# A change to a kernel

A Trainium2 kernel in raw Bass. Each change is traced through the code before it is run; then its result is given, and at the end why.

## The inputs

From the reference program:

~~~python
kernel_name = 'mk_recurrent_d1_jaxref_r2_63b9a3'
_drawn_inputs = setup_inputs
def setup_inputs(seed: int=0):
    np.random.seed(seed)
    _w = jnp.asarray
    def _L0_attn_setup():
        import jax, jax.numpy as jnp
        import numpy as np
        import math
        B, L, D, N = (8, 2048, 512, 16)
        key = jax.random.key(seed)
        k1, k2, k3, k4, k5, k6 = jax.random.split(key, 6)
        return {'x': jax.random.normal(k1, (B, L, D), dtype=jnp.float32), 'delta': jax.random.normal(k2, (D, N, 1), dtype=jnp.float32), 'alpha': jax.random.normal(k3, (D, N, 1), dtype=jnp.float32), 'beta': jax.random.normal(k4, (D, N, 1), dtype=jnp.float32), 'gamma': jax.random.normal(k5, (D, N), dtype=jnp.float32), 'omega': jax.random.normal(k6, (D,), dtype=jnp.float32)}
    _L0_attn_in = _L0_attn_setup()
    def _L0_ffn_setup():
        import jax, jax.numpy as jnp
        import numpy as np
        D_MODEL = 512
        NUM_EXPERTS = 8
        TOP_K = 2
        key = jax.random.key(seed)
        ks = jax.random.split(key, 5)
        scale = 1.0 / np.sqrt(D_MODEL)
        x = jax.random.normal(ks[0], (4, 1024, D_MODEL), dtype=jnp.float32)
        We = jax.random.uniform(ks[1], (NUM_EXPERTS, D_MODEL, D_MODEL), jnp.float32, -scale, scale)
        be = jax.random.uniform(ks[2], (NUM_EXPERTS, D_MODEL), jnp.float32, -scale, scale)
        Wg = jax.random.uniform(ks[3], (NUM_EXPERTS, D_MODEL), jnp.float32, -scale, scale)
        bg = jax.random.uniform(ks[4], (NUM_EXPERTS,), jnp.float32, -scale, scale)
        return {'x': x, 'We': We, 'be': be, 'Wg': Wg, 'bg': bg}
    _L0_ffn_in = _L0_ffn_setup()
    _d = {'L0_attn_x': _L0_attn_in['x'], 'L0_attn_delta': _L0_attn_in['delta'], 'L0_attn_alpha': _L0_attn_in['alpha'], 'L0_attn_beta': _L0_attn_in['beta'], 'L0_attn_gamma': _L0_attn_in['gamma'], 'L0_attn_omega': _L0_attn_in['omega'], 'L0_ffn_We': _L0_ffn_in['We'], 'L0_ffn_be': _L0_ffn_in['be'], 'L0_ffn_Wg': _L0_ffn_in['Wg'], 'L0_ffn_bg': _L0_ffn_in['bg']}
    _x0 = _d['L0_attn_x']
    _d['L0_attn_x'] = jax.random.normal(jax.random.fold_in(jax.random.key(seed), 1), (2, 4096, 512), dtype=_x0.dtype)
    del _x0
    return _d
def setup_inputs(seed=0):
    import zlib
    import numpy as np
    out = dict(_drawn_inputs(seed))
    spreads = {}
    factors = {'L0_ffn_be': 4.592}
    for name, (base, spread) in spreads.items():
        noise = np.random.default_rng([zlib.crc32(name.encode()), seed]).standard_normal(out[name].shape)
        drawn = base * np.exp(spread * noise) if base else spread * noise
        out[name] = jnp.asarray(drawn.astype(out[name].dtype))
    for name, factor in factors.items():
        out[name] = (out[name] * factor).astype(out[name].dtype)
    return out
~~~

## The kernel

This version passes the check below. Parts that the changes do not touch are left out, as marked.

~~~python
import concourse.bass as bass
from concourse import mybir
from contextlib import ExitStack
P = 128
D = 512
NB = 2
NT = 64
TPB = NT // NB
NS = 16
GC = P // NS
NG = D // GC
NQ = 4
GPQ = NG // NQ
NE = 8
NPAIR = NE * (NE - 1) // 2
MIN_ROUNDS = NT // 4
MAX_ROUNDS = -(-((NT * P + NPAIR * (P - 1)) // P) // 4)
NX = 4 * MAX_ROUNDS + 4
TF = 8
XS = 1024.0
TAPS_AT = 5
EPS = 1e-5
C_ID, C_TRI, C_MASK, C_DESC, C_PAIR, C_DA, C_DB, C_ONE, C_E0, C_E1, C_IOTA = (
    0, 128, 256, 264, 272, 300, 328, 356, 357, 358, 359)
NCST = 360
def program(nc, x, delta, alpha, beta, gamma, omega, weT, be, wgT, bg, cst, tok, out):
    f32, i32, bf16, f16 = mybir.dt.float32, mybir.dt.int32, mybir.dt.bfloat16, mybir.dt.float16
    ALU, ACT, AX = mybir.AluOpType, mybir.ActivationFunctionType, mybir.AxisListType
    with ExitStack() as ctx:
        def sb(name, shape, dt=f32):
            return ctx.enter_context(nc.sbuf_tensor(name, shape, dt))
        def sem(name):
            return ctx.enter_context(nc.semaphore(name))
        kr = nc.dram_tensor("kr", [D, 2 * P], f32, kind="Internal").ap()
        s_dram = nc.dram_tensor("s_rows", [NT * P, D], f32, kind="Internal").ap()
        table = nc.dram_tensor("slot_table", [NX * P, TF], f32, kind="Internal").ap()
        x_rows = x.rearrange("b l d -> (b l) d")
        out_rows = out.rearrange("b l d -> (b l) d")
        XN = sb("XN", [P, NQ, NT, P])
        R = sb("R", [P, NG, P])
        Tb = sb("Tb", [P, 2, GC, P])
        Xg = sb("Xg", [P, 2, GC, NT])
        Rg = sb("Rg", [P, 4, P])
        V = sb("V", [P, 2, 2, P])
        rhs2 = sb("rhs2", [P, 2, GC, NT])
        SC = sb("SC", [P, 2, NB, TPB + 1])
        maskcq = sb("maskcq", [P, NG, GC])
        C = sb("C", [P, NCST])
        tri16 = sb("tri16", [P, P], bf16)
        ones16 = sb("ones16", [P, P], bf16)
        wg = sb("wg", [P, NQ, NE])
        bgs = sb("bgs", [P, NE])
        om8 = sb("om8", [GC, NG])
        wmax = sb("wmax", [P, 4 * NE])
        scl = sb("scl", [P, 4])
        small = sb("small", [P, 14, NG])
        PW, SG, QP = small[:, 0:4], small[:, 4:6], small[:, 6:14]
        SLF = small[:, 12]
        ra = small[:, 0:8]
        pr28 = small[:, 8:12].rearrange("p a b -> p (a b)")[:, 0:8 * NPAIR].rearrange("p (a r) -> p a r", r=NPAIR)
        RT = sb("RT", [P, NPAIR * NT])
        CNT = sb("CNT", [P, NPAIR, NT], bf16)
        RB = sb("RB", [P, 1344])
        TOK = sb("TOK", [P, NT, TF])
        SLOT = sb("SLOT", [P, NT], i32)
        AB = sb("AB", [P, 2])
        EO = sb("EO", [1, P], i32)
# ... lines 68 to 71 left out
        carrier = sb("carrier", [1, 1])
        xnb = [m[:, u].rearrange("p a b -> p (a b)") for u in range(2) for m in (rhs2, Xg)]
        xnT = [RT[:, u * D:(u + 1) * D] for u in range(2)]
        cmask = RT[:, 2 * D:3 * D].rearrange("p (g d) -> p g d", d=GC)
        LG = RT[:, 0:D].rearrange("p (t e) -> p t e", e=NE)
        LQ = RT[:, D:2 * D].rearrange("p (t e) -> p t e", e=NE)
        LR = RT[:, 2 * D:3 * D].rearrange("p (t e) -> p t e", e=NE)
        SCAN = RT[:, :].rearrange("p (r t) -> p r t", t=NT)
        tab0 = CNT[:, :, :].rearrange("p r t -> p (r t)")[:, 0:2 * NX * TF].bitcast(f32)
        kS = [RB[0:GC, u * D:(u + 1) * D].rearrange("p (g j) -> p g j", g=4) for u in range(2)]
        cmg = RT[:, 3 * D:3 * D + 8 * GC].rearrange("p (u g d) -> p u g d", u=2, d=GC)
        OH = RB[:, 0:NPAIR * NT // 2].bitcast(bf16).rearrange("p (t r) -> p t r", r=NPAIR)
        TMP = RB[:, NPAIR * NT // 2:NPAIR * NT // 2 + NPAIR * 16].rearrange("p (t r) -> p t r", r=NPAIR)
# ... lines 85 to 89 left out
        lgS = [CNTf[0:NE, D:D + 2 * P], RB[0:NE, 2 * D:2 * D + 2 * P]]
        W16 = XN[:, 0:2].rearrange("p q t d -> p (q t d)").bitcast(f16).rearrange(
            "p (e f c h) -> p e f c h", e=NE, f=2, c=NQ)
        def lanes(memory, *counts):
            at = [memory[:, i * D:(i + 1) * D] for i in range(sum(counts))]
            return [at[sum(counts[:k]):sum(counts[:k + 1])] for k in range(len(counts))]
        early = XN[:, 2].rearrange("p t d -> p (t d)")
        BE = early[:, 0:NE * D].rearrange("p (e h) -> p e h", e=NE)
        xg, xm, xmT = lanes(early[:, NE * D:], 4, 2, 2)
        xmT = [m.bitcast(f16).rearrange("p (f k) -> p f k", f=2) for m in xmT]
        sg, og = lanes(R[:, NG // 2:].rearrange("p g j -> p (g j)"), 4, 4)
        wch = [Rg[:, :, :].rearrange("p k j -> p (k j)"), CNTf[:, 0:D]]
        stage = R[:, 0:NQ * D // P].rearrange("p g j -> p (g j)").rearrange("p (c h) -> p c h", c=NQ)
        spread = RT[:, 3 * D + 64:3 * D + 64 + P]
        ba, bb = lanes(Tb[:, :, :, :].rearrange("p u c j -> p (u c j)"), 2, 2)
        tt, = lanes(Xg[:, :, :, :].rearrange("p u c t -> p (u c t)"), 2)
        gg, = lanes(rhs2[:, :, :, :].rearrange("p u c t -> p (u c t)"), 2)
        TB = RT[:, 0:NX * TF].rearrange("p (i f) -> p i f", f=TF)
        bank = [ctx.enter_context(nc.psum_tensor(f"bank{i}", [P, D], f32)) for i in range(8)]
        pLG = bank[6][:, :].rearrange("p (t e) -> p t e", e=NE)
        s_const, s_be, s_tab = sem("s_const"), sem("s_be"), sem("s_tab")
        sc_zero = sem("sc_zero")
        tk_ready = sem("tk_ready")
        kz_out = sem("kz_out")
        lg_ev, lg_done = sem("lg_ev"), sem("lg_done")
        w_in, w_free = [sem("w_in0"), sem("w_in1")], sem("w_free")
        wm_ready, wm_done, scl_ready = sem("wm_ready"), sem("wm_done"), sem("scl_ready")
        hi_ready, lo_ready, xhi_ready, xlo_ready = sem("hi_ready"), sem("lo_ready"), sem("xhi_ready"), sem("xlo_ready")
        st_in = [sem("st_in0"), sem("st_in1")]
        s_sig = sem("s_sig")
        z_ready = sem("z_ready")
        cm_ready, pk_done, ks_ev, ks_om = sem("cm_ready"), sem("pk_done"), sem("ks_ev"), sem("ks_om")
        ks_out = [sem("ks_out0"), sem("ks_out1")]
        x_in = [sem(f"x_in{k}") for k in range(4)]
        st_ready, sd_ready, xn_norm = sem("st_ready"), sem("sd_ready"), sem("xn_norm")
        xn_placed, xT_done, xT_ev, gate_done = sem("xn_placed"), sem("xT_done"), sem("xT_ev"), sem("gate_done")
        rg_ready, xg_ready, vt_done, v_ev = sem("rg_ready"), sem("xg_ready"), sem("vt_done"), sem("v_ev")
        s1_done, s_ext, rhs2_ready = sem("s1_done"), sem("s_ext"), sem("rhs2_ready")
        t_in = [sem("t_in0"), sem("t_in1")]
        t_done, s2_done, o_ev = sem("t_done"), sem("s2_done"), sem("o_ev")
        s_out = [sem(f"s_out{q}") for q in range(NQ)]
        lg_read, m_ready, e_ready, oh_ready = sem("lg_read"), sem("m_ready"), sem("e_ready"), sem("oh_ready")
# ... lines 132 to 138 left out
        t_ready, g_ready, o_ready = sem("t_ready"), sem("g_ready"), sem("o_ready")
        block = ctx.enter_context(nc.Block())
        def col(c, n=1):
            return C[:, c:c + n]
        def need(eng, semaphore, value):
            if not isinstance(value, int) or value > 0:
                eng.wait_ge(semaphore, value)
        def experts_of(eng, n):
            both = eng.value_load(EO[0:1, bass.ds(n, 1)], min_val=0, max_val=NE * NE - 1)
            return both // NE, both % NE
        def each_round(eng, body):
            last = eng.value_load(last_round[0:1, 0:1], min_val=MIN_ROUNDS - 1, max_val=MAX_ROUNDS - 1)
            looped(eng, 0, MIN_ROUNDS, body)
            with eng.Fori(MIN_ROUNDS, MAX_ROUNDS) as i:
                with eng.If(i <= last):
                    body(i)
            return last
        def looped(eng, lo, hi, body, peel=1):
            for i in range(lo, lo + peel):
                body(i)
            if hi > lo + peel:
                with eng.Fori(lo + peel, hi) as i:
                    body(i)
        @block.sync
        def _(sp):
            x_tiles = x_rows.rearrange("(t p) (q d) -> p t q d", p=P, q=NQ)
            def tiles(i):
                for k in range(4):
                    need(sp, x_in[k], i * 16)
                    sp.dma_start(XN[:, :, bass.ds(i * 4 + k, 1), :].rearrange("p q o d -> p q (o d)"),
                                 x_tiles[:, bass.ds(i * 4 + k, 1)].rearrange("p o q d -> p (o q) d")
                                 ).then_inc(x_in[k], 16)
            tiles(0)
            sp.dma_start(C[:], cst).then_inc(s_const, 16)
            for k, a in enumerate((delta, alpha, beta, gamma)):
                sp.dma_start(PW[:, k, :], a).then_inc(s_const, 16)
            sp.dma_start(om8[:], omega).then_inc(s_const, 16)
            sp.dma_start(wg[:], wgT).then_inc(s_const, 16)
# ... lines 177 to 185 left out
            def chunks(i):
                for u in range(2):
                    need(sp, w_free, i * 2 + (u - 1))
                    sp.dma_start(wch[u].rearrange("p (o h) -> p o h", o=1), we_rows[:, bass.ds(i * 2 + u, 1), :]
                                 ).then_inc(w_in[u], 16)
            def load(i):
                tiles(i)
                chunks(i - 1)
# ... lines 194 to 196 left out
            for u in range(2):
                sp.wait_ge(ks_out[u], 16 * 8)
            kr_t = bass.AP(kr.tensor, 0, [[1, P], [2 * P, D], [1, P]])
            def blocks(i):
                for r in range(2):
                    g = i * 2 + r
                    need(sp, t_done, g - 1)
                    sp.dma_start(Tb[:, r], kr_t[:, bass.ds(g * GC, GC), :]).then_inc(t_in[r], 16)
            s_view = s_dram.rearrange("(t p) d -> p t d", p=P)
            def store_s(q, j):
                sp.wait_ge(o_ev, GPQ * (q + 1))
                sp.dma_start(s_view[:, bass.ds(j * 8, 8), q * P:(q + 1) * P], XN[:, q, bass.ds(j * 8, 8), :]
                             ).then_inc(s_out[q], 16)
            looped(sp, 0, 8, blocks)
            def half_expert(e, r):
                need(sp, lo_ready, e * 4 + (2 * r - 2))
                sp.dma_start(stage[:, 2 * r:2 * r + 2], weT[:, 2 * r:2 * r + 2, bass.ds(e, 1), :]
                             .rearrange("p c o h -> p c (o h)")).then_inc(st_in[r], 16)
            def quarter(q, m, stored):
                for r in range(2):
                    blocks(m * 2 + (GPQ // 2 * q + r))
                    if q > 1 and not (isinstance(m, int) and q == 3 and m == 3 and r == 1):
                        half_expert(m + (4 * (q - 2) + r), 1 - r)
                    for j in stored[r]:
                        store_s(q - 1, j)
# ... lines 222 to 235 left out
        def _(pool):
            G_ = nc.gpsimd
            G_.memset(V[:], 0.0)
            G_.memset(tab0, 0.0)
            pool.drain()
            G_.memset(tab0.rearrange("p (i f) -> p i f", f=TF)[:, :, 0:2].bitcast(i32), NT * P).then_inc(z_ready, 1)
            G_.memset(R[:, :, P - 1:P], 1.0)
            pool.wait_ge(s_const, 16 * 9)
            pool.wait_ge(s_sig, 1)
            G_.tensor_copy(tri16[:], col(C_TRI, P))
            G_.tensor_tensor(PW[:, 0], SG[:, 0], SG[:, 1], ALU.mult)
            G_.tensor_tensor(PW[:, 1], SG[:, 0], PW[:, 2], ALU.mult)
            G_.tensor_scalar(PW[:, 3], PW[:, 3], NS ** -0.5, None, ALU.mult)
            pool.drain()
            G_.tensor_scalar(QP[:, 0], PW[:, 0], -1.0, 1.0, ALU.mult, ALU.add)
            G_.tensor_tensor(PW[:, 2], PW[:, 3], PW[:, 1], ALU.mult)
            pool.drain()
            G_.tensor_tensor(PW[:, 3], PW[:, 2], QP[:, 0], ALU.mult)
            for k in range(7):
                w = 1 << k
                G_.tensor_tensor(R[:, :, P - 2 * w:P - w], R[:, :, P - w:P],
                                 QP[:, k].unsqueeze(2).to_broadcast([P, NG, w]), ALU.mult)
                G_.tensor_tensor(QP[:, k + 1], QP[:, k], QP[:, k], ALU.mult)
                pool.drain()
            mask = col(C_MASK, GC).unsqueeze(1).to_broadcast([P, NG, GC])
            G_.tensor_tensor(cmask, mask, PW[:, 2].unsqueeze(2).to_broadcast([P, NG, GC]), ALU.mult)
            G_.tensor_tensor(maskcq[:], mask, PW[:, 3].unsqueeze(2).to_broadcast([P, NG, GC]), ALU.mult)
            pool.drain()
            def cm(u, j):
                G_.tensor_copy(cmg[:, u], cmask[:, bass.ds(j * 4, 4), :]).then_inc(cm_ready, 1)
            cm(0, 0)
            cm(1, 1)
            kr_g = kr.rearrange("(g d) j -> d g j", d=GC)
            def taps(i, last):
                for u in range(2):
                    pool.wait_ge(ks_ev, i * 2 + (u + 1))
                    G_.tensor_tensor(kS[u][:, :, P - 1:P], kS[u][:, :, P - 1:P],
                                     om8[:, bass.ds(i * 8 + 4 * u, 4)].unsqueeze(2), ALU.add).then_inc(ks_om, 1)
                    pool.wait_ge(ks_om, i * 2 + (u + 1))
                    G_.dma_start(kr_g[:, bass.ds(i * 8 + 4 * u, 4), 0:P], kS[u]).then_inc(ks_out[u], 16)
                    if not last:
                        cm(u, i * 2 + (2 + u))
            with pool.Fori(0, 7) as i:
                taps(i, False)
            taps(7, True)
            G_.memset(SC[:], 0.0)
            G_.memset(ones16[:], 1.0).then_inc(sc_zero, 1)
            def then_dma():
                nc.gpsimd.tensor_tensor(carrier[:], C[0:1, 0:1], C[0:1, 0:1], ALU.add)
            def scatter(i):
                for k in range(8):
                    t = i * 8 + k
                    nc.gpsimd.tensor_copy(pay[:, k].bitcast(i32), TOK[:, bass.ds(t, 1), :].rearrange("p o f -> p (o f)").bitcast(i32))
                    nc.gpsimd.tensor_copy(six[:, k:k + 1], SLOT[:, bass.ds(t, 1)]).then_inc(pay_ready, 1)
                    pool.wait_ge(pay_ready, t + 1)
                    then_dma()
                    nc.gpsimd.indirect_dma_start(
                        out=table, out_offset=bass.IndirectOffsetOnAxis(ap=six[:, k:k + 1], axis=0),
                        in_=pay[:, k], in_offset=None).then_inc(sc_done, 16)
# ... lines 295 to 300 left out
            for b in range(4):
                G_.memset(xg[b], 0.0)
            pool.wait_ge(rg_ready, NG)
            for b in range(4):
                last = G_.memset(sg[b], 0.0)
            last.then_inc(g_ix, 1)
            pool.wait_ge(g_ix, 1)
            pool.wait_ge(s_tab, 32)
            def gather_x(b, n):
                nc.gpsimd.tensor_copy(gix[:, b], TB[:, bass.ds(n, 1), 0:2].bitcast(i32).rearrange("p o f -> p (o f)")
                                      ).then_inc(g_ix, 1)
                pool.wait_ge(g_ix, n + 2)
                then_dma()
                nc.gpsimd.indirect_dma_start(
                    out=xg[b], out_offset=None, in_=x_rows,
                    in_offset=bass.IndirectOffsetOnAxis(ap=gix[:, b, 0:1], axis=0),
                    bounds_check=NT * P - 1, oob_is_err=False).then_inc(gx[b], 16)
            def gather_s(b, n):
                nc.gpsimd.indirect_dma_start(
                    out=sg[b], out_offset=None, in_=s_dram,
                    in_offset=bass.IndirectOffsetOnAxis(ap=gix[:, b, 1:2], axis=0),
                    bounds_check=NT * P - 1, oob_is_err=False).then_inc(gs[b], 16)
            def give(b, n):
                nc.gpsimd.tensor_copy(oix[:, b:b + 1], TB[:, bass.ds(n, 1), 0:1].bitcast(i32).rearrange("p o f -> p (o f)")
                                      ).then_inc(o_ix, 1)
                pool.wait_ge(o_ix, n + 1)
                then_dma()
                nc.gpsimd.indirect_dma_start(
                    out=out_rows, out_offset=bass.IndirectOffsetOnAxis(ap=oix[:, b:b + 1], axis=0),
                    in_=og[b], in_offset=None,
                    bounds_check=NT * P - 1, oob_is_err=False).then_inc(o_out[b], 16)
            for n in range(4):
                gather_x(n, n)
# ... lines 334 to 337 left out
            def steps(i):
                for k in range(4):
                    n = i * 4 + k
                    if isinstance(n, int) and n == 0:
                        continue
                    pool.wait_ge(o_ready, n)
                    gather_x((k + 3) % 4, n + 3)
                    give((k + 3) % 4, n - 1)
                    gather_s((k + 3) % 4, n + 3)
# ... lines 347 to 355 left out
        def _(act):
            act.wait_ge(s_const, 16 * 9)
            nc.scalar.activation(SG, PW[:, 0:2], ACT.Sigmoid).then_inc(s_sig, 1)
            def taps(j, u, i):
                act.wait_ge(pk_done, j + 1)
                need(act, ks_out[u], i * 16)
                nc.scalar.activation(kS[u], bank[2 + u][0:GC, :].rearrange("p (g j) -> p g j", g=4),
                                     ACT.Copy).then_inc(ks_ev, 1)
            def root(i):
                act.wait_ge(st_ready, i + 1)
                nc.scalar.activation(sd[:], ve[:], ACT.Sqrt).then_inc(sd_ready, 1)
            def turned(t, b):
                act.wait_ge(xT_done, t + 1)
                need(act, gate_done, t - 1)
                nc.scalar.activation(xnT[b], bank[b][:, :], ACT.Copy).then_inc(xT_ev, 1)
            def logits(n, u):
                act.wait_ge(gate_done, n * 2 + 2)
                need(act, lg_done, n - 1)
                nc.scalar.activation(lgS[u], bank[4 + u][0:NE, 0:2 * P], ACT.Copy).then_inc(lg_ev, 1)
            def norm(i, with_taps=False):
                act.wait_ge(tk_ready, i + 1)
                for k in range(4):
                    t = i * 4 + k
                    need(act, xT_done, t - 3)
                    nc.scalar.activation(xnb[k].rearrange("p (q d) -> p q d", q=NQ),
                                         XN[:, :, bass.ds(t, 1), :].rearrange("p q o d -> p q (o d)"), ACT.Identity,
# ... lines 382 to 393 left out
            looped(act, 0, TAPS_AT, norm)
            looped(act, TAPS_AT, TAPS_AT + 8, lambda i: norm(i, True))
            looped(act, TAPS_AT + 8, NT // 4 - 1, norm, peel=0)
            norm(NT // 4 - 1)
            turned(NT - 1, 1)
            logits(NT // 2 - 1, 1)
            act.wait_ge(xn_placed, NT)
            act.wait_ge(kz_out, 32)
            def v_out(b, g):
                act.wait_ge(vt_done, g + 1)
                need(act, s1_done, g - 1)
                for o in range(2):
                    nc.scalar.activation(V[:, b, o].rearrange("p (h r) -> p h r", r=2 * NS)[:, :, o * NS:(o + 1) * NS],
                                         bank[b][:, 0:P].rearrange("p (h r) -> p h r", r=2 * NS)[:, :, o * NS:(o + 1) * NS],
                                         ACT.Copy).then_inc(v_ev, 1)
            def group_of(g):
                return XN[:, bass.ds(g // GPQ, 1), :, bass.ds(g % GPQ * GC, GC)].rearrange("p o t d -> p (o t) d")
            def power_copy(b, g):
                need(act, s2_done, g - 3)
                nc.scalar.activation(Rg[:, b], R[:, bass.ds(g, 1), :].rearrange("p o j -> p (o j)"), ACT.Copy
                                     ).then_inc(rg_ready, 1)
            def x_copy(b, g):
                need(act, t_done, g - 1)
                nc.scalar.activation(Xg[:, b], group_of(g).rearrange("p t d -> p d t"), ACT.Copy).then_inc(xg_ready, 1)
            def s_back(b, g):
                act.wait_ge(xn_placed, NT)
                act.wait_ge(s2_done, g + 1)
                nc.scalar.activation(group_of(g), bank[4 + b][:, :].rearrange("p (d t) -> p t d", d=GC),
                                     ACT.Copy).then_inc(o_ev, 1)
            act.wait_ge(w_free, 4 * NE)
            for g in range(3):
                power_copy(g, g)
            act.wait_ge(xT_done, NT)
            for g in range(2):
                x_copy(g, g)
            v_out(0, 0)
            def high_part(e, c):
                act.wait_ge(st_in[c // 2], e * 16 + 16)
                nc.scalar.activation(W16[:, bass.ds(e, 1), 0, c].rearrange("p o h -> p (o h)"), stage[:, c],
                                     ACT.Copy, scale=scl[:, 2:3]).then_inc(hi_ready, 1)
            def conv(i, split=False):
                for k in range(4):
                    g = i * 4 + k
                    if split:
                        high_part(i - NG // 8, k)
                    left = NG - 1 - g if isinstance(g, int) else NG
                    if left >= 1:
                        v_out((k + 1) % 2, g + 1)
                    if left >= 3:
                        power_copy((k + 3) % 4, g + 3)
                    if left >= 2:
                        x_copy(k % 2, g + 2)
                    s_back(k % 2, g)
            conv(0)
            act.wait_ge(m_ready, 1)
            nc.scalar.activation(ra[:, 4, :], ra[:, 3, :], ACT.Exp).then_inc(e_ready, 1)
            looped(act, 1, NG // 8, conv, peel=0)
            act.wait_ge(scl_ready, 1)
            for q in (0, 1):
                act.wait_ge(s_out[q], 16 * 8)
                looped(act, NG // 8 + 4 * q, NG // 8 + 4 * q + (4 if q == 0 else 3), lambda i: conv(i, True), peel=0)
            conv(NG // 4 - 1, True)
            act.wait_ge(s_tab, 32)
            act.wait_ge(o_ev, NG)
            def norm3(b, n, i):
                act.wait_ge(gx[b], i * 16 + 16)
                need(act, x3_done, n - 1)
                nc.scalar.activation(xm[b % 2], xg[b], ACT.Identity, bias=TB[:, bass.ds(n, 1), 4],
                                     scale=TB[:, bass.ds(n, 1), 5]).then_inc(xm_ready, 1)
            def high_x(b, n):
                act.wait_ge(x3_done, n + 1)
                need(act, mm_done, n - 1)
                nc.scalar.activation(xmT[b][:, 0], bank[b][:, :], ACT.Copy, scale=XS).then_inc(xhi_ready, 1)
            def biases(b, n):
                experts = experts_of(act, n)
                need(act, t_half, n - 1)
                for f, e, to in zip((2, 3), experts, (ba[b], bb[b])):
                    last = nc.scalar.activation(to, BE[:, bass.ds(e, 1), :].rearrange("p o h -> p (o h)"), ACT.Copy,
                                                scale=TB[:, bass.ds(n, 1), f])
                last.then_inc(b_ready, 1)
            def silu(b, n):
                act.wait_ge(t_ready, n + 1)
                need(act, o_ready, n - 1)
                nc.scalar.activation(gg[b], tt[b], ACT.Silu).then_inc(g_ready, 1)
            norm3(0, 0, 0)
# ... lines 479 to 481 left out
            def steps(i):
                for k in range(4):
                    n = i * 4 + k
                    high_x((k + 1) % 2, n + 1)
                    biases(k % 2, n)
                    if not (isinstance(n, int) and n == 0):
                        silu((k + 1) % 2, n - 1)
                    norm3((k + 2) % 4, n + 2, i + (k + 2) // 4)
# ... lines 490 to 492 left out
        def _(v):
            V_ = nc.vector
            def stats(i):
                for k in range(4):
                    v.wait_ge(x_in[k], i * 16 + 16)
                    V_.bn_stats(bst[:, k], XN[:, :, bass.ds(i * 4 + k, 1), :].rearrange("p q o d -> p q (o d)"))
            def variance(i):
                v.drain()
                for k in range(4):
                    V_.bn_aggr(mv[:, k], bst[:, k])
                v.drain()
                V_.tensor_scalar(ve[:], mv[:, :, 1], EPS, None, ALU.add).then_inc(st_ready, 1)
# ... lines 505 to 518 left out
            def chunk_maxima(i):
                for u in range(2):
                    v.wait_ge(w_in[u], i * 16 + 16)
                    V_.tensor_reduce(wmax[:, bass.ds(i * 2 + u, 1)], wch[u], AX.X, ALU.max,
                                     apply_absolute_value=True).then_inc(w_free, 1)
            def place(i):
                for k in range(4):
                    t = i * 4 + k
                    tile = XN[:, :, bass.ds(t, 1), :].rearrange("p q o d -> p q (o d)")
                    v.wait_ge(xn_norm, t + 1)
                    V_.tensor_scalar(tile, tile, TOK[:, bass.ds(t, 1), 5], TOK[:, bass.ds(t, 1), 4],
                                     ALU.mult, ALU.add).then_inc(xn_placed, 1)
            def norm(i):
                last = isinstance(i, int) and i == NT // 4 - 1
                if not last:
                    stats(i + 1)
                invert(i)
                if not last:
                    variance(i + 1)
                chunk_maxima(i)
                if not isinstance(i, int) or i > 0:
                    place(i - 1)
            stats(0)
            variance(0)
            v.wait_ge(s_const, 16 * 9)
            looped(v, 0, NT // 4 - 1, norm)
            norm(NT // 4 - 1)
            place(NT // 4 - 1)
            v.wait_ge(xn_placed, NT)
            v.wait_ge(xT_done, NT)
            v.wait_ge(sc_zero, 1)
            v.drain()
            V_.tensor_reduce(scl[:, 0:1], wmax[:], AX.X, ALU.max)
            v.drain()
            V_.tensor_copy(spread, scl[:, 0:1].to_broadcast([P, P])).then_inc(wm_ready, 1)
            def carry(g, b):
                pS = bank[2 + b][:, 0:NT]
                v.wait_ge(s1_done, g + 1)
                for s in range(NB):
                    V_.tensor_tensor_scan(
                        SC[:, b, s, 1:TPB + 1], QP[:, 7, bass.ds(g, 1)].to_broadcast([P, TPB]),
                        pS[:, s * TPB:(s + 1) * TPB], 0.0, ALU.mult, ALU.add).then_inc(s_ext, 1)
                v.drain()
                need(v, s2_done, g - 1)
                V_.tensor_tensor(
                    rhs2[:, b].rearrange("p d (s t) -> p d s t", s=NB),
                    maskcq[:, bass.ds(g, 1), :].rearrange("p o d -> p (o d)").unsqueeze(2).unsqueeze(3)
                    .to_broadcast([P, GC, NB, TPB]),
                    SC[:, b, :, 0:TPB].unsqueeze(1).to_broadcast([P, GC, NB, TPB]), ALU.mult
                ).then_inc(rhs2_ready, 1)
            bc = lambda a, n: a.unsqueeze(2).to_broadcast([P, NT, n])
            desc = col(C_DESC, NE).unsqueeze(1).to_broadcast([P, NT, NE])
            flat = lambda a: a.rearrange("p r t -> p (r t)")
            counts, scan = flat(CNT[:, :, :]), flat(SCAN)
            HALF = NPAIR * NT // 2
            def weight_scale():
                v.wait_ge(wm_done, 1)
                V_.tensor_reduce(scl[:, 0:1], bank[7][:, 0:P], AX.X, ALU.max)
                v.drain()
                V_.tensor_scalar(scl[:, 0:1], scl[:, 0:1], 2.0 ** -100, None, ALU.max)
                v.drain()
                V_.tensor_scalar(scl[:, 0:1].bitcast(i32), scl[:, 0:1].bitcast(i32), 0x7f800000, None, ALU.bitwise_and)
                v.drain()
                V_.tensor_scalar(scl[:, 1:2], scl[:, 0:1], 2.0 ** -12 / XS, None, ALU.mult)
                V_.tensor_scalar(scl[:, 3:4], scl[:, 0:1], 1.5 * 2.0 ** -13, None, ALU.mult)
                v.drain()
                V_.reciprocal(scl[:, 2:3], scl[:, 3:4])
# ... lines 586 to 588 left out
            def low_part(e, c):
                v.wait_ge(hi_ready, e * 4 + (c + 1))
                V_.scalar_tensor_tensor(out=W16[:, bass.ds(e, 1), 1, c].rearrange("p o h -> p (o h)"),
                                        in0=stage[:, c], scalar=scl[:, 2:3],
                                        in1=W16[:, bass.ds(e, 1), 0, c].rearrange("p o h -> p (o h)"),
                                        op0=ALU.mult, op1=ALU.subtract).then_inc(lo_ready, 1)
            def logits():
                v.wait_ge(lg_done, NT // 2)
                V_.tensor_tensor(LG, pLG, bgs[:, :].unsqueeze(1).to_broadcast([P, NT, NE]), ALU.add)
                v.drain()
            def greatest(m):
                V_.tensor_reduce(ra[:, m], LG, AX.X, ALU.max)
                v.drain()
                V_.tensor_tensor(LQ, LG, bc(ra[:, m], NE), ALU.is_equal)
                v.drain()
            def lowest(r):
                V_.tensor_tensor(LQ, LQ, desc, ALU.mult)
                v.drain()
                V_.tensor_reduce(ra[:, r], LQ, AX.X, ALU.max)
                v.drain()
            def without(r):
                V_.tensor_tensor(LQ, desc, bc(ra[:, r], NE), ALU.is_equal)
                v.drain()
                V_.scalar_tensor_tensor(out=LG, in0=LQ, scalar=-3.0e38, in1=LG, op0=ALU.mult, op1=ALU.add)
                v.drain()
# ... lines 614 to 629 left out
            def one_hot(h):
                for u in range(2):
                    v.wait_ge(ks_out[u], 16 * 8)
                v.wait_ge(lg_done, NT // 2)
                t = slice(h * NT // 2, (h + 1) * NT // 2)
                V_.tensor_tensor(OH[:, t], col(C_PAIR, NPAIR).unsqueeze(1).to_broadcast([P, NT // 2, NPAIR]),
                                 ra[:, 6, t].unsqueeze(2).to_broadcast([P, NT // 2, NPAIR]), ALU.is_equal
                                 ).then_inc(oh_ready, 1)
            def weights():
                v.wait_ge(e_ready, 1)
                V_.tensor_scalar(ra[:, 0], ra[:, 4], 1.0, None, ALU.add)
                V_.tensor_scalar(ra[:, 1], ra[:, 2], -1.0, 1.0, ALU.mult, ALU.add)
                v.drain()
                V_.reciprocal(ra[:, 5], ra[:, 0])
                v.drain()
                V_.tensor_tensor(ra[:, 4], ra[:, 4], ra[:, 5], ALU.mult)
                v.drain()
            def weight(f):
                k1, k2 = ((2, 1), (1, 2))[f]
                V_.tensor_tensor(ra[:, 0], ra[:, 5], ra[:, k1], ALU.mult)
                V_.tensor_tensor(ra[:, 3], ra[:, 4], ra[:, k2], ALU.mult)
                v.drain()
                V_.tensor_tensor(TOK[:, :, 2 + f], ra[:, 0], ra[:, 3], ALU.add)
                v.drain()
                V_.tensor_scalar(TOK[:, :, 6 + f], TOK[:, :, 2 + f], scl[:, 1:2], None, ALU.mult)
            def count(c):
                v.wait_ge(cnt_done, c + 1)
                V_.tensor_copy(CNT[:, :, 16 * c:16 * c + 16],
                               bank[7 - c % 2][:, 0:16 * NPAIR].rearrange("p (t r) -> p r t", r=NPAIR)
                               ).then_inc(cnt_ev, 1)
                v.drain()
            def running(h):
                V_.tensor_tensor_scan(scan[:, h * HALF:(h + 1) * HALF], col(C_ONE).to_broadcast([P, HALF]),
                                      counts[:, h * HALF:(h + 1) * HALF],
                                      scan[:, HALF - 1:HALF] if h else 0.0, ALU.mult, ALU.add)
                v.drain()
            def before_tile():
                V_.tensor_tensor(scan, scan, counts, ALU.subtract)
                v.drain()
# ... lines 669 to 693 left out
            def first_slot():
                V_.tensor_tensor(SCAN, SCAN, pr28[:, 3].unsqueeze(2).to_broadcast([P, NPAIR, NT]), ALU.add)
                v.drain()
# ... lines 697 to 709 left out
            def slot(c):
                v.wait_ge(pre_done, c + 1)
                V_.tensor_tensor(TMP, bank[7 - c % 2][:, 0:16 * NPAIR].rearrange("p (t r) -> p t r", r=NPAIR),
                                 SCAN[:, :, 16 * c:16 * c + 16].rearrange("p r t -> p t r"), ALU.add
                                 ).then_inc(pre_ev, 1)
                v.drain()
                V_.tensor_tensor(TMP, TMP, OH[:, 16 * c:16 * c + 16], ALU.mult)
                v.drain()
                V_.tensor_reduce(SLF[:, 16 * c:16 * c + 16], TMP, AX.X, ALU.add)
                v.drain()
# ... lines 720 to 734 left out
            def tile_experts():
                v.wait_ge(eo_done, 1)
                V_.tensor_copy(EO[:], bank[6][0:1, 0:P]).then_inc(eo_ready, 1)
            g = 0
            def then(*parts):
                nonlocal g
                carry(g, g % 2)
                g += 1
                for part, *args in parts:
                    part(*args)
# ... lines 745 to 772 left out
            v.wait_ge(s_tab, 32)
            v.wait_ge(o_ev, NG)
            def low_x(b, n):
                v.wait_ge(xhi_ready, n + 1)
                V_.scalar_tensor_tensor(out=xmT[b][:, 1], in0=bank[b][:, :], scalar=XS, in1=xmT[b][:, 0],
                                        op0=ALU.mult, op1=ALU.subtract).then_inc(xlo_ready, 1)
            def bias(b, n):
                v.wait_ge(b_ready, n + 1)
                V_.tensor_tensor(ba[b], ba[b], bb[b], ALU.add).then_inc(b_used, 1)
            def combine_a(b, n):
                v.wait_ge(b_used, n + 1)
                v.wait_ge(mm_done, n + 1)
                need(v, g_ready, n - 1)
                V_.scalar_tensor_tensor(out=tt[b], in0=bank[2 + b][:, :], scalar=TB[:, bass.ds(n, 1), 6], in1=ba[b],
                                        op0=ALU.mult, op1=ALU.add).then_inc(t_half, 1)
            def combine_b(b, n):
                v.wait_ge(t_half, n + 1)
                V_.scalar_tensor_tensor(out=tt[b], in0=bank[4 + b][:, :], scalar=TB[:, bass.ds(n, 1), 7], in1=tt[b],
                                        op0=ALU.mult, op1=ALU.add).then_inc(t_ready, 1)
            def final(b, n, i):
                v.wait_ge(gs[b], i * 16 + 16)
                v.wait_ge(g_ready, n + 1)
                V_.tensor_tensor(gg[b % 2], gg[b % 2], sg[b], ALU.mult)
                v.drain()
                need(v, o_out[b], i * 16)
                V_.tensor_tensor(og[b], gg[b % 2], xg[b], ALU.add).then_inc(o_ready, 1)
            low_x(0, 0)
            def steps(i):
                for k in range(4):
                    n = i * 4 + k
                    first = isinstance(n, int) and n == 0
                    if not first:
                        combine_a((k + 1) % 2, n - 1)
                    low_x((k + 1) % 2, n + 1)
                    if not first:
                        combine_b((k + 1) % 2, n - 1)
                    bias(k % 2, n)
                    if not first:
                        final((k + 3) % 4, n - 1, i if k > 0 else i - 1)
# ... lines 812 to 814 left out
            final(3, last * 4 + 3, last)
        @block.tensor
        def _(pe):
            ident = col(C_ID, P)
            pe.wait_ge(s_const, 16 * 9)
            def taps(j, u):
                pe.wait_ge(cm_ready, j + 1)
                need(pe, ks_ev, j - 1)
                for k in range(4):
                    last = nc.tensor.matmul(bank[2 + u][0:GC, k * P:(k + 1) * P], cmg[:, u, k],
                                            R[:, bass.ds(j * 4 + k, 1), :].rearrange("p o j -> p (o j)"),
                                            start=True, stop=True)
                last.then_inc(pk_done, 1)
            def turn(t, b):
                pe.wait_ge(xn_norm, t + 1)
                need(pe, xT_ev, t - 1)
                for c in range(NQ):
                    last = nc.tensor.transpose(bank[b % 2][:, c * P:(c + 1) * P], xnb[b][:, c * P:(c + 1) * P], ident)
                last.then_inc(xT_done, 1)
            def gate(t, b, n, u, k):
                pe.wait_ge(xT_ev, t + 1)
                if k == 0:
                    need(pe, lg_ev, n - 1)
                for c in range(NQ):
                    last = nc.tensor.matmul(bank[4 + u][0:NE, k * P:(k + 1) * P], wg[:, c], xnT[b][:, c * P:(c + 1) * P],
                                            start=(c == 0), stop=(c == NQ - 1))
                last.then_inc(gate_done, 1)
            def gate_turn(n, u):
                pe.wait_ge(lg_ev, n + 1)
                for k in range(2):
                    last = nc.tensor.matmul(bank[6][:, bass.ds(n * 2 * NE + k * NE, NE)], lgS[u][:, k * P:(k + 1) * P],
                                            ident[0:NE, 0:NE], start=True, stop=True)
                last.then_inc(lg_done, 1)
            def norm(i, with_taps=False):
                first = isinstance(i, int) and i == 0
                for k in range(4):
                    turn(i * 4 + k, k)
                    if not (first and k == 0):
                        gate(i * 4 + (k - 1), (k - 1) % 2, i * 2 + (k + 1) // 2 - 1, (k + 1) // 2 % 2 ^ 1, (k - 1) % 2)
                    if k % 2 == 1 and not (first and k == 1):
                        gate_turn(i * 2 + (k // 2 - 1), 1 - k // 2)
                    if with_taps and k % 2 == 0:
                        taps(i * 2 + (k // 2 - 2 * TAPS_AT), k // 2)
            looped(pe, 0, TAPS_AT, norm)
            looped(pe, TAPS_AT, TAPS_AT + 8, lambda i: norm(i, True), peel=1)
            looped(pe, TAPS_AT + 8, NT // 4, norm, peel=0)
            gate(NT - 1, 1, NT // 2 - 1, 1, 1)
            gate_turn(NT // 2 - 1, 1)
            def v_turn(g, k):
                pe.wait_ge(rg_ready, g + 1)
                need(pe, v_ev, g * 2 - 2)
                nc.tensor.transpose(bank[k % 2][:, 0:P], Rg[:, k], ident).then_inc(vt_done, 1)
            def states(g, k):
                pe.wait_ge(xg_ready, g + 1)
                pe.wait_ge(v_ev, g * 2 + 2)
                need(pe, s_ext, g * 2 - 2)
                for h in range(4):
                    for o in range(2):
                        last = nc.tensor.matmul(bank[2 + k % 2][32 * h:32 * h + 32, 0:NT],
                                                V[:, k % 2, o, 32 * h:32 * h + 32], Xg[:, k % 2, 2 * h + o],
                                                start=(o == 0), stop=(o == 1))
                last.then_inc(s1_done, 1)
            def within(g, k, i):
                pe.wait_ge(t_in[k % 2], i * 32 + 16 * (k // 2 + 1))
                need(pe, o_ev, g - 1)
                for c in range(GC):
                    last = nc.tensor.matmul(bank[4 + k % 2][:, c * NT:(c + 1) * NT], Tb[:, k % 2, c], Xg[:, k % 2, c],
                                            start=(c == 0), stop=False)
                last.then_inc(t_done, 1)
            def before(g, k):
                pe.wait_ge(rhs2_ready, g + 1)
                nc.tensor.matmul(bank[4 + k % 2][:, :], Rg[:, k], rhs2[:, k % 2].rearrange("p d t -> p (d t)"),
                                 start=False, stop=True).then_inc(s2_done, 1)
            def conv(i):
                for k in range(4):
                    g = i * 4 + k
                    more = not (isinstance(g, int) and g == NG - 1)
                    if more:
                        v_turn(g + 1, (k + 1) % 4)
                    within(g, k, i)
                    if more:
                        states(g + 1, (k + 1) % 4)
                    before(g, k)
                    if isinstance(g, int):
                        after(g)
            oh = OH.rearrange("p t r -> p (t r)")
            def pairs(c, weights, done):
                nc.tensor.matmul(bank[7 - c % 2][:, 0:16 * NPAIR], weights[:],
                                 oh[:, c * 16 * NPAIR:(c + 1) * 16 * NPAIR], start=True, stop=True).then_inc(done, 1)
            def after(g):
                if g == 0:
                    pe.wait_ge(wm_ready, 1)
                    nc.tensor.matmul(bank[7][:, 0:P], spread, ident, start=True, stop=True).then_inc(wm_done, 1)
                for c in {5: (0, 1), 6: (2, 3)}.get(g, ()):
                    pe.wait_ge(oh_ready, 2)
                    need(pe, cnt_ev, c - 1)
                    pairs(c, ones16, cnt_done)
                for c in {10: (0, 1), 13: (2,), 14: (3,)}.get(g, ()):
                    pe.wait_ge(cnt_ev, 4)
                    need(pe, pre_ev, c - 1)
                    pairs(c, tri16, pre_done)
                if g == 19:
                    pe.wait_ge(ab_ready, 1)
                    pe.wait_ge(pre_ev, 4)
                    nc.tensor.matmul(bank[6][0:1, 0:P], AB[:, 0:1], ident, start=True, stop=True).then_inc(eo_done, 1)
            v_turn(0, 0)
            states(0, 0)
            for i in range(5):
                conv(i)
            looped(pe, 5, NG // 4 - 1, conv, peel=0)
            conv(NG // 4 - 1)
            def turn3(n, b):
                pe.wait_ge(xm_ready, n + 1)
                need(pe, xlo_ready, n - 1)
                for c in range(NQ):
                    last = nc.tensor.transpose(bank[b][:, c * P:(c + 1) * P], xm[b][:, c * P:(c + 1) * P], ident)
                last.then_inc(x3_done, 1)
            def products(n, b, ea, eb):
                pe.wait_ge(xlo_ready, n + 1)
                need(pe, t_ready, n - 1)
                for c in range(NQ):
                    for y, e in ((2, ea), (4, eb)):
                        for f in range(2):
                            nc.tensor.matmul(bank[y + b][:, :], xmT[b][:, 0, c * P:(c + 1) * P],
                                             W16[:, bass.ds(e, 1), f, c].rearrange("p o h -> p (o h)"),
                                             start=(c == 0 and f == 0), stop=False)
                    for y, e in ((2, ea), (4, eb)):
                        last = nc.tensor.matmul(bank[y + b][:, :], xmT[b][:, 1, c * P:(c + 1) * P],
                                                W16[:, bass.ds(e, 1), 0, c].rearrange("p o h -> p (o h)"),
                                                start=False, stop=(c == NQ - 1))
                last.then_inc(mm_done, 1)
            pe.wait_ge(lo_ready, NQ * NE)
            pe.wait_ge(eo_ready, 1)
            turn3(0, 0)
            def steps(i):
                for k in range(4):
                    n = i * 4 + k
                    ea, eb = experts_of(pe, n)
                    turn3(n + 1, (k + 1) % 2)
                    products(n, k % 2, ea, eb)
            each_round(pe, steps)
def constants():
# ... lines 957 to 960 left out
    c[:, C_TRI:C_TRI + P] = p[:, None] < p[None, :]
    c[:, C_MASK:C_MASK + GC] = p[:, None] // NS == np.arange(GC)
    c[:, C_DESC:C_DESC + NE] = NE - np.arange(NE)
    pairs = [(a, b) for a in range(NE) for b in range(a + 1, NE)]
    c[:, C_PAIR:C_PAIR + NPAIR] = 1 + np.arange(NPAIR)
    for k, at in ((0, C_DA), (1, C_DB)):
        c[:, at:at + NPAIR - 1] = np.diff([pair[k] for pair in pairs])
    c[:, C_ONE] = 1
    c[:, C_E0] = p // NS % 2 == 0
    c[:, C_E1] = p // NS % 2 == 1
    c[:, C_IOTA] = p * P
# ... lines 972 to 975 left out
def kernel(L0_attn_x, L0_attn_delta, L0_attn_alpha, L0_attn_beta, L0_attn_gamma, L0_attn_omega,
# ... lines 977 to 979 left out
    from concourse.bass_utils import run_bass_kernel_spmd as run
    states = lambda a: np.ascontiguousarray(np.asarray(a).reshape(NG, P).T)
    cst, tok = constants()
    arrays = {
        "x": np.ascontiguousarray(L0_attn_x),
        "delta": states(L0_attn_delta), "alpha": states(L0_attn_alpha),
        "beta": states(L0_attn_beta), "gamma": states(L0_attn_gamma),
        "omega": np.ascontiguousarray(np.asarray(L0_attn_omega).reshape(NG, GC).T),
        "weT": np.ascontiguousarray(np.asarray(L0_ffn_We).reshape(NE, D, NQ, P).transpose(3, 2, 0, 1)),
        "be": np.ascontiguousarray(L0_ffn_be),
# ... lines 990 to 994 left out
    args = [nc.dram_tensor(f"in_{n}", a.shape, mybir.dt.from_np(a.dtype), kind="ExternalInput").ap()
            for n, a in arrays.items()]
    out = nc.dram_tensor("out", L0_attn_x.shape, mybir.dt.float32, kind="ExternalOutput").ap()
# ... lines 998 to 1001 left out
~~~

## The check

Each version is built for the chip and then run in the instruction-level simulator with its race detector on. The run must end, and the outputs must be finite and agree with the reference within bounds. A version can fail by a data race, a semaphore race, a deadlock, NaN or inf, wrong values, a read of memory that it has not written, or a refusal by the build. The simulator fills memory that was never written with NaN and refuses most reads of bytes that still belong to an earlier tile.

## Change 1, to the kernel above

~~~diff
--- before.py
+++ after.py
@@ -44,7 +44,7 @@
         V = sb("V", [P, 2, 2, P])
         rhs2 = sb("rhs2", [P, 2, GC, NT])
         SC = sb("SC", [P, 2, NB, TPB + 1])
-        maskcq = sb("maskcq", [P, NG, GC])
+        maskcq = sb("maskcq", [P, NG, 2])
         C = sb("C", [P, NCST])
         tri16 = sb("tri16", [P, P], bf16)
         ones16 = sb("ones16", [P, P], bf16)
@@ -105,7 +105,9 @@
         tt, = lanes(Xg[:, :, :, :].rearrange("p u c t -> p (u c t)"), 2)
         gg, = lanes(rhs2[:, :, :, :].rearrange("p u c t -> p (u c t)"), 2)
         TB = RT[:, 0:NX * TF].rearrange("p (i f) -> p i f", f=TF)
-        bank = [ctx.enter_context(nc.psum_tensor(f"bank{i}", [P, D], f32)) for i in range(8)]
+        psum = ctx.enter_context(nc.psum_tensor("psum", [P, 8, D], f32))
+        bank = [psum[:, i] for i in range(8)]
+        PO = psum[:, 2:6, 0:2 * NT].rearrange("p h (o t) -> p h o t", o=2)
         pLG = bank[6][:, :].rearrange("p (t e) -> p t e", e=NE)
         s_const, s_be, s_tab = sem("s_const"), sem("s_be"), sem("s_tab")
         sc_zero = sem("sc_zero")
@@ -259,7 +261,8 @@
                 pool.drain()
             mask = col(C_MASK, GC).unsqueeze(1).to_broadcast([P, NG, GC])
             G_.tensor_tensor(cmask, mask, PW[:, 2].unsqueeze(2).to_broadcast([P, NG, GC]), ALU.mult)
-            G_.tensor_tensor(maskcq[:], mask, PW[:, 3].unsqueeze(2).to_broadcast([P, NG, GC]), ALU.mult)
+            G_.tensor_tensor(maskcq[:], col(C_E0, 2).unsqueeze(1).to_broadcast([P, NG, 2]),
+                             PW[:, 3].unsqueeze(2).to_broadcast([P, NG, 2]), ALU.mult)
             pool.drain()
             def cm(u, j):
                 G_.tensor_copy(cmg[:, u], cmask[:, bass.ds(j * 4, 4), :]).then_inc(cm_ready, 1)
@@ -415,11 +418,11 @@
             def x_copy(b, g):
                 need(act, t_done, g - 1)
                 nc.scalar.activation(Xg[:, b], group_of(g).rearrange("p t d -> p d t"), ACT.Copy).then_inc(xg_ready, 1)
-            def s_back(b, g):
+            def s_back(g):
                 act.wait_ge(xn_placed, NT)
                 act.wait_ge(s2_done, g + 1)
-                nc.scalar.activation(group_of(g), bank[4 + b][:, :].rearrange("p (d t) -> p t d", d=GC),
-                                     ACT.Copy).then_inc(o_ev, 1)
+                nc.scalar.activation(group_of(g).rearrange("p t (h o) -> p t h o", h=4),
+                                     PO.rearrange("p h o t -> p t h o"), ACT.Copy).then_inc(o_ev, 1)
             act.wait_ge(w_free, 4 * NE)
             for g in range(3):
                 power_copy(g, g)
@@ -434,16 +437,16 @@
             def conv(i, split=False):
                 for k in range(4):
                     g = i * 4 + k
-                    if split:
-                        high_part(i - NG // 8, k)
                     left = NG - 1 - g if isinstance(g, int) else NG
                     if left >= 1:
                         v_out((k + 1) % 2, g + 1)
                     if left >= 3:
                         power_copy((k + 3) % 4, g + 3)
+                    s_back(g)
                     if left >= 2:
                         x_copy(k % 2, g + 2)
-                    s_back(k % 2, g)
+                    if split:
+                        high_part(i - NG // 8, k)
             conv(0)
             act.wait_ge(m_ready, 1)
             nc.scalar.activation(ra[:, 4, :], ra[:, 3, :], ACT.Exp).then_inc(e_ready, 1)
@@ -552,7 +555,7 @@
             v.drain()
             V_.tensor_copy(spread, scl[:, 0:1].to_broadcast([P, P])).then_inc(wm_ready, 1)
             def carry(g, b):
-                pS = bank[2 + b][:, 0:NT]
+                pS = bank[b][:, P:P + NT]
                 v.wait_ge(s1_done, g + 1)
                 for s in range(NB):
                     V_.tensor_tensor_scan(
@@ -561,10 +564,10 @@
                 v.drain()
                 need(v, s2_done, g - 1)
                 V_.tensor_tensor(
-                    rhs2[:, b].rearrange("p d (s t) -> p d s t", s=NB),
+                    rhs2[:, b, 0:2].rearrange("p d (s t) -> p d s t", s=NB),
                     maskcq[:, bass.ds(g, 1), :].rearrange("p o d -> p (o d)").unsqueeze(2).unsqueeze(3)
-                    .to_broadcast([P, GC, NB, TPB]),
-                    SC[:, b, :, 0:TPB].unsqueeze(1).to_broadcast([P, GC, NB, TPB]), ALU.mult
+                    .to_broadcast([P, 2, NB, TPB]),
+                    SC[:, b, :, 0:TPB].unsqueeze(1).to_broadcast([P, 2, NB, TPB]), ALU.mult
                 ).then_inc(rhs2_ready, 1)
             bc = lambda a, n: a.unsqueeze(2).to_broadcast([P, NT, n])
             desc = col(C_DESC, NE).unsqueeze(1).to_broadcast([P, NT, NE])
@@ -870,21 +873,24 @@
                 need(pe, s_ext, g * 2 - 2)
                 for h in range(4):
                     for o in range(2):
-                        last = nc.tensor.matmul(bank[2 + k % 2][32 * h:32 * h + 32, 0:NT],
+                        last = nc.tensor.matmul(bank[k % 2][32 * h:32 * h + 32, P:P + NT],
                                                 V[:, k % 2, o, 32 * h:32 * h + 32], Xg[:, k % 2, 2 * h + o],
                                                 start=(o == 0), stop=(o == 1))
                 last.then_inc(s1_done, 1)
             def within(g, k, i):
                 pe.wait_ge(t_in[k % 2], i * 32 + 16 * (k // 2 + 1))
-                need(pe, o_ev, g - 1)
+                need(pe, o_ev, g)
                 for c in range(GC):
-                    last = nc.tensor.matmul(bank[4 + k % 2][:, c * NT:(c + 1) * NT], Tb[:, k % 2, c], Xg[:, k % 2, c],
-                                            start=(c == 0), stop=False)
+                    last = nc.tensor.matmul(PO[:, c // 2, c % 2], Tb[:, k % 2, c], Xg[:, k % 2, c],
+                                            start=(c % 2 == 0), stop=False)
                 last.then_inc(t_done, 1)
             def before(g, k):
                 pe.wait_ge(rhs2_ready, g + 1)
-                nc.tensor.matmul(bank[4 + k % 2][:, :], Rg[:, k], rhs2[:, k % 2].rearrange("p d t -> p (d t)"),
-                                 start=False, stop=True).then_inc(s2_done, 1)
+                for h in range(4):
+                    q = slice(32 * h, 32 * h + 32)
+                    last = nc.tensor.matmul(PO[:, h].rearrange("p o t -> p (o t)"), Rg[q, k],
+                                            rhs2[q, k % 2, 0:2].rearrange("p d t -> p (d t)"), start=False, stop=True)
+                last.then_inc(s2_done, 1)
             def conv(i):
                 for k in range(4):
                     g = i * 4 + k
@@ -892,9 +898,9 @@
                     if more:
                         v_turn(g + 1, (k + 1) % 4)
                     within(g, k, i)
+                    before(g, k)
                     if more:
                         states(g + 1, (k + 1) % 4)
-                    before(g, k)
                     if isinstance(g, int):
                         after(g)
             oh = OH.rearrange("p t r -> p (t r)")
~~~

### Trace

1. The hunks, in order.
   - `maskcq` shrinks to [P, NG, 2].
   - The eight PSUM tensors become one `psum` [P, 8, D]; `bank[i]` is a view. `PO` is banks 2 to 5, columns 0:128, as [P, 4, 2, 64].
   - `maskcq` is filled from `col(C_E0, 2)` times `PW[:, 3]`.
   - `s_back(g)` reads `PO`, not bank 4+b.
   - ACT `conv` order becomes v_out, power_copy, s_back, x_copy, high_part.
   - `carry` reads `bank[b][:, P:P + NT]` and, of `rhs2`, writes only `rhs2[:, b, 0:2]`.
   - `states` writes banks 0/1, columns 128:192. `within` writes `PO` and waits `o_ev` g, not g-1. `before` is four 32-row matmuls.
   - PE `conv` runs `before(g)` ahead of `states(g + 1)`.

2. Is the arithmetic kept? The old mask was `p // NS == d`, d in 0..7. Quadrant h holds partitions 32h..32h+31, hence channels 2h and 2h+1. `C_E0` is 357 and `C_E1` is 358, so two columns give even and odd 16-blocks. For h=3, partition 100: 100//16=6, even, so o=0 and channel 6=2·3+0. Partition 120 gives 7, o=1. Every dropped term was multiplied by zero. The product is the same.

3. Are the shapes and operands legal? `Rg[q, k]` is [32, 128] and `rhs2[q, k % 2, 0:2]` is [32, 128], both starting at 0, 32, 64 or 96. The Trainium skill's TensorE page allows row tiles at those four starts. Output is [128, 128] fp32, 512 bytes in bank 2+h. `s_back` has output [P, 64, 4, 2] with steps 128, 2, 1 and input [P, 64, 4, 2] with steps 1, 512, 64. Both are one partition dim and three free dims, and the later steps stay inside a row, 32768 elements for the output in `XN` and 4096 for the input. ACT reads four banks in one instruction, with the counts equal. The one PSUM tensor is 8·512·4 = 16384 bytes per partition, exactly PSUM.

4. Do the accumulate bits work? In `within`, c=0 has `start=True`: it clears bank 2 in all quadrants and writes columns 0:64. c=1 has `start=False` on 64:128, where bits are clear, so it overwrites. c=2 starts bank 3, and so on to c=6 in bank 5. `before` then adds into 0:128, all bits set. No other start reaches banks 2 to 5 in between. In `states`, each quadrant has o=0 start then o=1 directly after, on the same columns; the transpose of `v_turn` never falls between them. These sums are intact.

5. Could row tiles collide in one bank? Four row tiles of `before` may overlap in time, but h goes to bank 2+h, so each has its own. The preceding `within` matmuls use all rows, and matmuls start and complete in program order. The next PE work after `before` is bank 0/1, then perhaps 6/7. Clean.

6. Banks 0/1 now serve three engines: is every pair ordered? For group g, bank g%2:
   - `v_turn(g)` waits `v_ev` 2g-2, so v_out(g-2) is read out.
   - v_out(g) waits `vt_done` g+1.
   - `states(g)` waits `v_ev` 2g+2, so v_out(g) has finished before the bank is written again.
   - carry(g) waits `s1_done` g+1.
   - `v_turn(g + 2)` has no `s_ext` wait. Can it write while DVE still scans group g? PE reaches it in step g+1, after `before(g)` waited `rhs2_ready` g+1. That increment is on the multiply after both scans and a drain. For g=0: v_turn(2) follows rhs2_ready 1. For g=61: v_turn(63), in step 62, follows rhs2_ready 62.
   - v_out(g+2) waits for v_turn(g+2), so ACT and DVE never share the bank either.

7. Banks 2 to 5: `within(g)` waits `o_ev` g, i.e. s_back(g-1) complete. At g=0 there is no wait; g=1 needs 1; g=63 needs 63. s_back(g) waits `s2_done` g+1, incremented by the last of the four matmuls, after the other three by PE completion order. The single buffer is guarded both ways.

8. Entry to the phase: does within(0) hit banks 2/3 with tap readouts, or 4/5 with logits, still being read? `states(0, 0)` comes first on PE and waits `xg_ready` 1 and `v_ev` 2, increments of ACT instructions issued after all taps and logits; ACT is strict FIFO. `gate_turn` also waited the last `lg_ev`, and the loads of `Tb` follow `ks_out`. Bank 0 for v_turn(0) is behind `xT_ev` NT in the last gate.

9. Exit: turn3(0, 0) writes bank 0; before(63) already needed `rhs2_ready` 64. products(0) writes banks 2 and 4, products(1) banks 3 and 5; turn3 waited `xm_ready`, which ACT raises only past `act.wait_ge(o_ev, NG)`. Ordered.

10. Does the new order close a cycle? PE step g needs rg_ready g+2, v_ev 2g, o_ev g, rhs2_ready g+1, then xg_ready g+2 and v_ev 2g+4. ACT step g needs vt_done g+2, s1_done g, s2_done g, then s2_done g+1, then t_done g+1.
    - g=0: v_turn(1), within(0), before(0) after carry(0), which needs only states(0). v_out(1) gives v_ev 4, so states(1) runs.
    - g=1: within(1) needs s_back(0), satisfied by s2_done 1. x_copy(2) needs t_done 1 and precedes states(2).
    - g=62: states(63) needs x_copy(63), made in ACT step 61, and v_out(63), first in step 62.
    - Step 63 has no v_turn or states. Every need points backward.
    - `after(g)` runs with the same set of PE work issued as earlier, so its DVE waits see no less.

11. high_part now stands last. Step 32 runs high_part(0, 0) after s_back(32), which needs carry(32). If DVE called low_part(0, 0) ahead of carry(32), there would be a ring. Printed `then` runs carry before its parts; the loop lines of this stretch are left out, so no fault can be read there. SP: half_expert(m, 1) wants lo_ready 4m, from step 31+4m, whose Tb is already issued; half 0 of m+1 wants 4m+2, from step 33+4m, likewise issued. Both resolve. ACT's `s_out[1]` wait before step 48 needs SP past lo_ready 14, step 45, already behind.

12. Buffers: x_copy(g+2) after t_done g+1 overwrites `Xg[g%2]`; states(g) preceded within(g), so both readers are finished. power_copy(g+3) still follows before(g-1). rhs2[b] is rewritten after s2_done g-1, covering before(g-2). Columns 2:8 of `rhs2` are not read until `silu` writes `gg`. W16 bytes of e 0..3 lie in quarter 0, stored before step 32.

13. Weighing: no fault is found. The riskiest new access is v_turn(g+2) beside the DVE scan of bank g%2, closed by `pe.wait_ge(rhs2_ready, g + 1)` in the moved `before`. Remaining doubt rests on unseen DVE loop order and on the builder taking the row slices. The forecast is a pass.

Verdict before the run: it passes the check (chance of passing: 88 in 100).

### Result

The version passed the check.

## Why change 1 passed

A near version failed with a data race:

~~~text
PsumBankConflict: PSUM bank conflict (core 0): PE WRITE(bank4) and the earlier PE WRITE(bank4) both use PSUM bank 4, partitions 0-31, and nothing orders them: the earlier instruction is PE instruction #667 and engine PE is only synchronized with PE instructions through #650. PSUM collision: two Tensor Engine matmuls from different row tiles (stationary operands at SBUF partitions 0 and 32, tiling mode 32x128) write the same PSUM bank quadrant (partitions 0-127 and 0-127) without ordering. The PE array runs different row tiles of one tiling mode concurrently; on trn2 this is NRT error 1004 (PSUM_COLLISION) at 4 or more fp32 columns per matmul and silently wrong sums at 1-2 columns.
[cut]
~~~

From that version to this one (the hunks that bear on the fault; 6 others are left out):

~~~diff
--- before.py
+++ after.py
@@ -106,5 +106,7 @@
         gg, = lanes(rhs2[:, :, :, :].rearrange("p u c t -> p (u c t)"), 2)
         TB = RT[:, 0:NX * TF].rearrange("p (i f) -> p i f", f=TF)
-        bank = [ctx.enter_context(nc.psum_tensor(f"bank{i}", [P, D], f32)) for i in range(8)]
+        psum = ctx.enter_context(nc.psum_tensor("psum", [P, 8, D], f32))
+        bank = [psum[:, i] for i in range(8)]
+        PO = psum[:, 2:6, 0:2 * NT].rearrange("p h (o t) -> p h o t", o=2)
         pLG = bank[6][:, :].rearrange("p (t e) -> p t e", e=NE)
         s_const, s_be, s_tab = sem("s_const"), sem("s_be"), sem("s_tab")
@@ -878,8 +880,8 @@
             def within(g, k, i):
                 pe.wait_ge(t_in[k % 2], i * 32 + 16 * (k // 2 + 1))
-                need(pe, o_ev, g - 1)
+                need(pe, o_ev, g)
                 for c in range(GC):
-                    last = nc.tensor.matmul(bank[4 + k % 2][:, c * NT:(c + 1) * NT], Tb[:, k % 2, c], Xg[:, k % 2, c],
-                                            start=(c == 0), stop=False)
+                    last = nc.tensor.matmul(PO[:, c // 2, c % 2], Tb[:, k % 2, c], Xg[:, k % 2, c],
+                                            start=(c % 2 == 0), stop=False)
                 last.then_inc(t_done, 1)
             def before(g, k):
@@ -887,7 +889,6 @@
                 for h in range(4):
                     q = slice(32 * h, 32 * h + 32)
-                    last = nc.tensor.matmul(bank[4 + k % 2][:, 2 * h * NT:(2 * h + 2) * NT], Rg[q, k],
-                                            rhs2[q, k % 2, 0:2].rearrange("p d t -> p (d t)"),
-                                            start=False, stop=(h == 3))
+                    last = nc.tensor.matmul(PO[:, h].rearrange("p o t -> p (o t)"), Rg[q, k],
+                                            rhs2[q, k % 2, 0:2].rearrange("p d t -> p (d t)"), start=False, stop=True)
                 last.then_inc(s2_done, 1)
             def conv(i):
~~~

The most fragile new access is `before`. It splits one 128-row matmul into four, whose stationary operands `Rg[q, k]` start at partitions 0, 32, 64 and 96, so they are four row tiles. All four write 128 output partitions. What keeps this right is the target `PO[:, h]`: `PO` is `psum[:, 2:6, 0:2 * NT]`, so row tile h has bank 2+h to itself.

The near version had the same four row tiles but wrote `bank[4 + k % 2][:, 2 * h * NT:(2 * h + 2) * NT]`. Its columns were disjoint, yet all four went to one bank. The message names row tiles at partitions 0 and 32 writing bank 4 with nothing ordering them, which fits h = 0 and h = 1 at an even k. The deciding rule is in the message and also in the Trainium skill's PSUM page: different row tiles must not write one bank × quadrant at the same time, whatever the columns.

Spreading over four banks leaves a single output buffer. `need(pe, o_ev, g)` guards it against the reader, and `s_back` waits `s2_done` g+1. `within` now starts each bank at even c, so `before` adds onto set bits. The state sums moved to columns 128:192 of banks 0/1. There, `before(g)` waits `rhs2_ready` g+1 ahead of `v_turn(g + 2)`, so the scan of that bank has ended.

The trace in hindsight. The forecast was right. Step 5 decided it: "h goes to bank 2+h, so each has its own" is exactly what separates this version from the near one. Step 13 ranked the scan beside `v_turn(g + 2)` as riskiest; that closure also holds, with `rhs2_ready` 62 for g = 61 recounted. Step 11 rested on left-out lines for the DVE order of carry and low_part; the pass settles that no ring arises there in this run. The doubt about the builder taking 32-row slices is settled as well, since the version was built. How the chip itself behaves was not run.

To carry over. When a full-height matmul is split into row tiles at partitions 0, 32, 64 and 96, check that no two row tiles write one PSUM bank × quadrant without a wait or an explicit drain between them, for example by giving each its own bank; disjoint columns of one bank are not enough. If that uses up a double buffer, recount the wait that guards the single one against its reader.
